# A change to a kernel

A Trainium2 kernel in raw Bass. Each change is traced through the code before it is run; then its result is given, and at the end why.

## The inputs

From the reference program:

~~~python
kernel_name = 'mk_adaln_d1_jaxref_r8_f5c877'
~~~

The reference program's inputs, by name, type and shape:

~~~text
L0_attn_x: float32 [8, 256, 128]
L0_attn_Wq: float32 [16, 128, 64]
L0_attn_Wk: float32 [16, 128, 64]
L0_attn_Wv: float32 [16, 128, 64]
L0_attn_Wp: float32 [1024, 128]
L0_attn_bp: float32 [128]
L0_attn_rel_table: float32 [33, 16]
L0_ffn_Wr: float32 [128, 8]
L0_ffn_br: float32 [8]
L0_ffn_W1: float32 [8, 128, 512]
L0_ffn_b1: float32 [8, 512]
L0_ffn_W2: float32 [8, 512, 128]
L0_ffn_b2: float32 [8, 128]
L0_ffn_gamma: float32 [128]
L0_ffn_beta: float32 [128]
L0_ffn_token_mask: int32 [4, 256]
L0_c: float32 [8, 128]
L0_wmod: float32 [128, 768]
~~~

## The kernel

This version passes the check below. Parts that the changes do not touch are left out, as marked.

~~~python
import concourse.bass as bass
from concourse import mybir
from contextlib import ExitStack
def adaln_attention_moe_kernel(nc, x, Wq, Wk, Wv, Wp, bp, rel_table, Wr, br, W1, b1, W2, b2,
                               gamma, beta, c, wmod, out):
    f32 = mybir.dt.float32
    f32r = mybir.dt.float32r
    bf16 = mybir.dt.bfloat16
    i32 = mybir.dt.int32
    ALU = mybir.AluOpType
    ACT = mybir.ActivationFunctionType
    X = mybir.AxisListType.X
    B, T, C = x.shape
    H, _, D = Wq.shape
    E, _, F = W1.shape
    P = 128
    REL = 16
    NT = B * T // P
    TPB = T // P
    assert (T, C, D, H, TPB) == (256, P, 64, 16, 2)
    CAP = -(-B * T * 5 // (4 * E))
    SLOTS = E * CAP
    TRASH = SLOTS
    NOWHERE = 2 * B * T
    SLOT_TILES = SLOTS // P
    PAIR = 2 * CAP // P
    HALF = CAP % P
    assert 2 * CAP == PAIR * P and 2 * HALF == P
    HG = 4
    NHG = H // HG
    GROUPS = B * NHG
    UNROLL = 2 * NHG
    FT = F // P
    EPS = 1e-5
    NEG = -1e30
    SCALE = float(D) ** -0.5
    BAND = P + T - 1
    BITS = 30
    DIGIT = 3
    ROUNDS = BITS // DIGIT
# ... lines 41 to 47 stand in the diff
        def sb(name, shape, dt=f32, within=ctx):
            return within.enter_context(nc.sbuf_tensor(name, shape, dt))
        def sem(name):
            return ctx.enter_context(nc.semaphore(name))
        mod_dram = nc.dram_tensor("mod_dram", [B, MODS * C], f32, kind="Internal").ap()
        band_dram = nc.dram_tensor("band_dram", [H, BAND], f32, kind="Internal").ap()
        h2_dram = nc.dram_tensor("h2_dram", [B * T, C], f32, kind="Internal").ap()
        ye_dram = nc.dram_tensor("ye_dram", [B * T * 2, C], f32, kind="Internal").ap()
        ident = sb("ident", [P, P])
        xr = sb("xr", [P, NT, C])
        hn = sb("hn", [P, NT + TPB, C])
        mod = sb("mod", [P, B, MODS, C])
# ... lines 60 to 67 left out
        mv = sb("mv", [P, NT, 2])
        rstd = sb("rstd", [P, NT])
        rstd_all = sb("rstd_all", [P, NT])
        NEWTON = 3
        LN2_POOL_LINKS = 2
        nwt = sb("nwt", [P, 3, NT])
# ... lines 74 to 77 left out
        rv = sb("rv", [P, 14, NT])
        M1, M2, BEST, E1, W0, W1_, SL, SL2, SE, SE2, G1, G2, ONEP, SPARE = range(14)
# ... lines 80 to 82 left out
        cand = sb("cand", [P, 1 + CANDS, E], i32)
# ... lines 84 to 107 left out
        h2_cur = sb("h2_cur", [P, TPB, C], f32, attn)
        h2T = sb("h2T", [P, T], f32, attn)
        stats2 = sb("stats2", [P, TPB, 6], f32, attn)
        mv2 = sb("mv2", [P, TPB, 2], f32, attn)
        nw2 = sb("nw2", [P, 4, TPB], f32, attn)
        gtmp = sb("gtmp", [P, 2, TPB, C], f32, attn)
# ... lines 114 to 130 left out
        uT = sb("uT", [P, 2, HG, T], f32, attn)
# ... lines 132 to 139 left out
        y_got = sb("y_got", [P, NT, 2, C])
# ... lines 141 to 147 left out
        ggb = sb("ggb", [P, B, C])
        xgb = sb("xgb", [P, NT, C])
        out_sb = sb("out_sb", [P, NT, C])
        banks = ctx.enter_context(nc.psum_tensor("banks", [P, 8, 512], f32))
        KU, SP_, TP, OB, AUX, HT0 = (0, 1), (2, 3), (4, 5), 6, 7, 2
        ld_x0 = sem("ld_x0")
        ld_x, ld_w, ld_wp, ld_c, ld_mod, ld_tab, ld_small, ld_bias, st_band = (
            sem(n) for n in ("ld_x", "ld_w", "ld_wp", "ld_c", "ld_mod", "ld_tab", "ld_small",
                             "ld_bias", "st_band"))
# ... lines 157 to 175 left out
        oN_ready, h2_made = sem("oN_ready"), sem("h2_made")
        h2T_ready, h2T_copied = sem("h2T_ready"), sem("h2T_copied")
        lg_ready, lg_copied = sem("lg_ready"), sem("lg_copied")
        inv_made = sem("inv_made")
        dve_chain = sem("dve_chain")
        ln2_pool, ln2_dve = sem("ln2_pool"), sem("ln2_dve")
        attn_made, x2_made, norm2_made, h2_kept = (
            sem("attn_made"), sem("x2_made"), sem("norm2_made"), sem("h2_kept"))
# ... lines 184 to 186 left out
        masks_made, prefix_ready = sem("masks_made"), sem("prefix_ready")
        sel_made, pos_ready = sem("sel_made"), sem("pos_ready")
        ld_xe = [sem(f"ld_xe{e}") for e in range(E)]
# ... lines 190 to 196 stand in the diff
        x_ready, x_copied = sem("x_ready"), sem("x_copied")
# ... lines 198 to 203 stand in the diff
        LAG_S, LAG_T, LAG_U, LAG_O = 2, 3, 4, 5
        TRANSPOSES, G_IN_STEP = (0, 1, 2, 3, 8, 9), ((), (8, 9), (10, 11, 12), (13,))
        CONSTS = 9 + CANDS
        W_BANK = (4, 5, 6, 7, 4, 5, 6, 7, 4, 5, 6, 4, 5, 6)
# ... lines 208 to 222 stand in the diff
                return [(t, 0, P) for t in range(whole)] + [(mid, 0, HALF)]
            return [(mid, HALF, P)] + [(t, 0, P) for t in range(mid + 1, PAIR)]
        def flip(ap):
            return ap.rearrange("p (t n) -> p t n", n=P)[:, :, ::-1]
        def heads_of(q):
            k = (q - 4) if q < 8 else (q - 10)
            return slice(k % 2 + 8 * (k // 2), k % 2 + 8 * (k // 2) + 7, 2)
        class Links:
            def __init__(self, eng, chain, base=0, alone=False):
                self.eng, self.chain, self.count, self.alone = eng, chain, base, alone
            def __call__(self, ins):
                self.count = self.count + 1
                ins.then_inc(self.chain, 1)
                self.eng.wait_ge(self.chain, reached(self.eng, self.count) if self.alone else self.count)
        wait_register = {}
        def reached(eng, value):
            if isinstance(value, int):
                return value
            if eng not in wait_register:
                wait_register[eng] = eng.alloc_register("reached")
            eng.reg_mov(wait_register[eng], value)
            eng.wait_ge(id_made, 1)
            return wait_register[eng]
        def pT_part(r, a, k):
            part = pT1[:, r, a, :, :] if k == 2 else pT0[:, r, a, 2 * k:2 * k + 2, :]
            return part.rearrange("p h t -> p (h t)")
        def w_at(at):
            return at // NHG
        def has(at, lag):
            return 0 <= at - lag < GROUPS
        def attention(eng, step):
            for m in range(UNROLL):
                step(m, m, m // NHG)
            with eng.Fori(1, GROUPS // UNROLL) as i:
                for j in range(UNROLL):
                    step(UNROLL * i + j, UNROLL + j, 2 * i + j // NHG)
            for m in range(GROUPS, STEPS):
                step(m, m, m // NHG)
        @block.sync
        def _(sp):
            sp.dma_start(cT[:, :], c.rearrange("b k -> k b"), allow_slow_non_contiguous=True).then_inc(ld_c, 16)
            sp.dma_start(wmod_sb[:, :], wmod).then_inc(ld_mod, 16)
            sp.dma_start(wqk[:, 0, :, :], Wq.rearrange("h c d -> c h d")).then_inc(ld_w, 16)
            sp.dma_start(wqk[:, 1, :, :], Wk.rearrange("h c d -> c h d")).then_inc(ld_w, 16)
            x_tiles = x.rearrange("b (t p) n -> p (b t) n", p=P)
            sp.dma_start(xr[:, TPB:, :], x_tiles[:, TPB:, :]).then_inc(ld_x, 16)
            sp.wait_ge(modrow_made, 1)
            sp.dma_start(mod_dram, modrow[:, :, :].rearrange("b a n -> b (a n)")).then_inc(st_mod, 16)
            sp.wait_ge(band_made, 1)
            sp.dma_start(band_dram, band[:, :]).then_inc(st_band, 16)
            sp.wait_ge(st_mod, 16)
            sp.dma_start(mod[:, 0:2, :, :].rearrange("p b a n -> p b (a n)"), mod_dram[0:2, :].partition_broadcast(P)
                         ).then_inc(ld_mod0, 16)
            sp.wait_ge(st_band, 16)
            sp.dma_start(bias_sb[:, :, :], bass.AP(band_dram.tensor, 0, [[1, P], [BAND, H], [1, T]])
                         ).then_inc(ld_bias, 16)
            sp.dma_start(wv[:, :, :], Wv.rearrange("h c d -> c h d")).then_inc(ld_wp, 16)
            sp.dma_start(wp_sb[:, :, :], Wp.rearrange("(g p) n -> p g n", p=P)).then_inc(ld_wp, 16)
            sp.dma_start(mod[:, 2:, :, :].rearrange("p b a n -> p b (a n)"), mod_dram[2:, :].partition_broadcast(P)
                         ).then_inc(ld_modr, 16)
            for dst, src in ((gamma_bc, gamma), (beta_bc, beta), (br_bc, br)):
                sp.dma_start(dst[:, :], src.partition_broadcast(P)).then_inc(ld_small, 16)
            sp.dma_start(b2_bc[:, :, :], b2.partition_broadcast(P)).then_inc(ld_small, 16)
            sp.dma_start(wr_sb[:, :], Wr).then_inc(ld_small, 16)
            sp.dma_start(b1_sb[:, :, :], b1.rearrange("e (f p) -> p e f", p=P), allow_slow_non_contiguous=True).then_inc(ld_small, 16)
            sp.wait_ge(zero_set, 1)
            sp.dma_start(ye_dram.rearrange("(p a) n -> p a n", p=P),
                         zeros[:, :].unsqueeze(1).to_broadcast([P, 2 * NT, C])).then_inc(zero_st, 16)
            sp.wait_ge(h2_kept, B)
            sp.dma_start(h2_dram.rearrange("(t p) n -> p t n", p=P), hn[:, 0:NT, :]).then_inc(st_h2, 16)
            sp.wait_ge(lg_copied, B + 1)
# ... lines 294 to 309 stand in the diff
            nc.gpsimd.memset(ones_bf[:, :], 1.0).then_inc(const_made, 1)
            pool.wait_ge(id_set, 1)
            nc.gpsimd.affine_select(out=ident[:, :], in_=ident[:, :], compare_op=ALU.not_equal,
# ... lines 313 to 315 left out
            nc.gpsimd.memset(h2_cur[:, :, :], 0.0).then_inc(h2_made, 1)
# ... lines 317 to 335 left out
            t_, s_ = nc.gpsimd.tensor_tensor, nc.gpsimd.tensor_scalar
            def input_of(b):
                links = Links(pool, hn_chain, 4 * (b - 1))
                hb, xb = hn[:, 2 * b:2 * b + TPB, :], xr[:, 2 * b:2 * b + TPB, :]
                def each(ap):
                    return ap[:, 2 * b:2 * b + TPB].unsqueeze(2).to_broadcast([P, TPB, C])
                links(t_(hb, xb, each(mv[:, :, 0]), op=ALU.subtract))
                links(t_(hb, hb, each(rstd[:, :]), op=ALU.mult))
                links(t_(hb, hb, both(mod[:, b, CA, :]), op=ALU.mult))
                links(t_(hb, hb, both(mod[:, b, SA, :]), op=ALU.add))
            def step(m, at, w):
                if at == 0:
                    pool.wait_ge(stats_made, 1)
                    pool.wait_ge(ld_mod0, 16)
# ... lines 350 to 356 stand in the diff
                if at % NHG == 2 and late:
                    xb = xr[:, bass.ds(2 * b, TPB), :]
                    pool.wait_ge(attn_made, reached(pool, b + 1))
                    links(t_(gtmp[:, 1, :, :], gtmp[:, 0, :, :], mods(GA), op=ALU.mult))
                    t_(xb, xb, gtmp[:, 1, :, :], op=ALU.add).then_inc(x2_made, 1)
                if has(at, LAG_S):
                    n, r = m - LAG_S, at % 2
                    for k, (lo, hi) in enumerate(((0, P), (P, P + T))):
                        pool.wait_ge(inv_made, reached(pool, 2 * n + k + 1))
                        part = S2[:, r, :, lo:hi]
                        t_(part, part, rowinv[:, r, HG * k:HG * k + HG].unsqueeze(2)
                           .to_broadcast([P, HG, hi - lo]), op=ALU.mult).then_inc(normed, 1)
                if at % NHG == 0 and has(at, 0):
                    pool.wait_ge(hT_copied, reached(pool, w + 1))
                    if w_at(at) >= 2:
                        pool.wait_ge(s_ready, reached(pool, 3 * (m - 5) + 3))
                    for k in (HI, LO):
                        nc.gpsimd.tensor_copy(hTq[:, w_at(at) % 2, k, :].rearrange("p (t n) -> p t n", n=P),
                                              flip(hTk[:, w_at(at) % 2, k, :].bitcast(f32))).then_inc(hTq_made, 1)
                if at < B - 1:
                    input_of(at + 1)
                if at == B - 1:
                    nc.gpsimd.memset(hn[:, NT:, :], 0.0).then_inc(hn_chain, 4)
                if at % NHG == 3 and late:
                    links.count = LN2_POOL_LINKS * b + 1
                    pool.wait_ge(h2T_ready, reached(pool, w - 1))
                    pool.wait_ge(norm2_made, reached(pool, b + 1))
                    links(t_(gtmp[:, 1, :, :], gtmp[:, 0, :, :], mods(CB), op=ALU.mult))
                    t_(h2_cur[:, :, :], gtmp[:, 1, :, :], mods(SB), op=ALU.add).then_inc(h2_made, 1)
                    pool.wait_ge(h2_made, reached(pool, b + 2))
                    nc.gpsimd.tensor_copy(hn[:, bass.ds(2 * b, TPB), :], h2_cur[:, :, :]).then_inc(h2_kept, 1)
            attention(pool, step)
            pool.wait_ge(ld_small, 16 * 6)
            def per_batch(ap):
                return ap.unsqueeze(1).to_broadcast([P, B, C])
            t_(ggb[:, :, :], mod[:, :, GB, :], per_batch(gamma_bc[:, :]), op=ALU.mult).then_inc(ggb_made, 1)
            t_(out_sb[:, 0:B, :], mod[:, :, GB, :], per_batch(beta_bc[:, :]), op=ALU.mult).then_inc(ggb_made, 1)
            pool.wait_ge(ggb_made, 2)
            t_(xgb[:, :, :].rearrange("p (b t) n -> p b t n", t=TPB),
               xr[:, :, :].rearrange("p (b t) n -> p b t n", t=TPB),
               out_sb[:, 0:B, :].unsqueeze(2).to_broadcast([P, B, TPB, C]), op=ALU.add).then_inc(ggb_made, 1)
            pool.wait_ge(tiles_known, 1)
            for a in range(2):
                t_(tile_val[:, :, :, a, :], tile_is[:, :, :, :], each_slot_tile(digit[:, a, :, :]), op=ALU.mult
# ... lines 401 to 403 left out
            for q in range(E // 2):
                for t in range(PAIR):
                    nc.gpsimd.indirect_dma_start(
                        out=xe_sb[:, q, t, :], out_offset=None, in_=h2_dram,
                        in_offset=bass.IndirectOffsetOnAxis(ap=token_of[:, 1, PAIR * q + t:PAIR * q + t + 1], axis=0),
                        bounds_check=B * T - 1, oob_is_err=False).then_inc(ld_xe[2 * q + (t > PAIR // 2)], 16)
            pool.wait_ge(row_made, 1)
            pool.wait_ge(zero_st, 16)
            for q in range(E // 2):
                for t in range(PAIR):
                    pool.wait_ge(y_copied, 4 * q + (1, 1, 3, 4, 4)[t])
                    nc.gpsimd.indirect_dma_start(
                        out=ye_dram, out_offset=bass.IndirectOffsetOnAxis(
# ... lines 417 to 425 stand in the diff
            act.dma_start(tabT[:, :], rel_table.rearrange("r h -> h r"), allow_slow_non_contiguous=True).then_inc(ld_tab, 16)
            act.dma_start(bp_bc[:, :], bp.partition_broadcast(P)).then_inc(ld_tab, 16)
            act.wait_ge(ld_c, 16)
            nc.scalar.activation(silu[:, 0, :], cT[:, :], ACT.Exp, scale=-1.0).then_inc(silu_exp, 1)
            def weights_out(q):
# ... lines 431 to 435 left out
                else:
                    dst = A_r[:, HI, heads_of(q), :] if q < 8 else G[:, heads_of(q), :]
                    nc.scalar.activation(dst, src.rearrange("p (g n) -> p g n", g=4), ACT.Copy,
                                         scale=SCALE if q < 8 else 1.0).then_inc(wt_high if q < 8 else g_copied, 1)
            for q in range(8):
                weights_out(q)
            def step(m, at, w):
                def exps(ks):
# ... lines 444 to 446 left out
                    for k in ks:
                        h = k % HG
                        part = S2[:, r, h, P:P + T] if k // HG else S2[:, r, h, 0:P]
                        act.wait_ge(biased, 2 * HG * n + k + 1)
                        nc.scalar.activation(part, part, ACT.Exp, scale=-1.0,
                                             bias=rowmin[:, r, k:k + 1],
# ... lines 453 to 490 left out
                if at % NHG == 0 and 2 <= w_at(at) < B + 2:
# ... lines 492 to 496 left out
            nc.scalar.activation(rv[:, E1, :], rv[:, SPARE, :], ACT.Exp).then_inc(e1_made, 1)
            for e in range(E):
                for f in range(FT):
                    act.wait_ge(f_ready, FT * e + f + 1)
                    if e >= 2:
                        act.wait_ge(y_ready, e - 1)
# ... lines 503 to 519 stand in the diff
            pe.wait_ge(const_made, CONSTS)
            pe.wait_ge(id_made, 1)
            def weights(q):
# ... lines 523 to 527 left out
                elif q < 8:
# ... lines 529 to 534 left out
                for g in range(4):
                    out_ = banks[:, W_BANK[q], g * P:(g + 1) * P]
                    if q in TRANSPOSES:
                        gg = 4 * (q % 2) + g
                        last = tr(out_, w_[:, 2 * gg:2 * gg + 2, :].rearrange("p h d -> p (h d)"), ident[:, :])
                        continue
                    h = range(H)[heads_of(q)][g]
                    lo = D * (h % 2)
                    l, r = (wkT, wqT) if q < 8 else (wvT, wp_sb)
                    last = mm(out_, l[lo:lo + D, h // 2, :], r[lo:lo + D, h // 2, :], start=True, stop=True)
# ... lines 545 to 547 left out
            for k, (lo, hi) in enumerate(((0, 512), (512, MODS * C))):
                mm(banks[0:B, k, 0:hi - lo], silu[:, 1, :], wmod_sb[:, lo:hi],
# ... lines 550 to 560 left out
            def step(m, at, w):
# ... lines 562 to 611 left out
                def h2_transposed(here):
                    if not here or at % NHG or w_at(at) < 2:
                        return
                    pe.wait_ge(h2_made, w - 1)
# ... lines 616 to 619 left out
                    last.then_inc(h2T_ready, 1)
# ... lines 621 to 630 left out
                if at % NHG == 1 and w_at(at) >= 2:
                    pe.wait_ge(oT_copied, w - 1)
                    pe.wait_ge(lg_copied, w - 1)
# ... lines 634 to 650 left out
                if at % NHG == 2 and w_at(at) < B:
                    pe.wait_ge(hcur_made, w + 2)
                    pe.wait_ge(hT_copied, w + 1)
                    if w_at(at) >= 2:
                        pe.wait_ge(attn_made, w - 1)
# ... lines 656 to 692 left out
            def prefix(bank, mask):
                out_ = banks[:, bank, 0:NT * E].rearrange("p (t e) -> p t e", e=E)
# ... lines 695 to 715 left out
            def expert_in(e):
                q, tiles = e // 2, range(PAIR // 2 + 1) if e % 2 == 0 else range(PAIR // 2 + 1, PAIR)
                pe.wait_ge(ld_xe[e], 16 * len(tiles))
                if e >= 2:
                    pe.wait_ge(x_copied, e - 1)
                for t in tiles:
                    last = tr(banks[:, e % 2, (t - tiles[0]) * P:(t - tiles[0] + 1) * P], xe_sb[:, q, t, :], ident[:, :])
                last.then_inc(x_ready, 1)
            def first(e):
# ... lines 725 to 732 left out
            def second(e):
# ... lines 734 to 737 left out
                for k, (tile, first_row, end_row) in enumerate(y_tiles(e)):
                    lo = tile * P + first_row - CAP * (e % 2)
                    for f in range(FT):
                        last = mm(banks[first_row:end_row, 6 + e % 2, k * C:(k + 1) * C],
                                  gT[:, e % 2, f, lo:lo + end_row - first_row], w2_sb[:, e, f, :],
                                  start=f == 0, stop=f == FT - 1)
                last.then_inc(y_ready, 1)
            for e in range(E + 1):
                if e < E:
                    expert_in(e)
                    first(e)
                if e >= 1:
                    second(e - 1)
        @block.vector
# ... lines 752 to 771 stand in the diff
            v.tensor_tensor(silu[:, 1, :], cT[:, :], silu[:, 2, :], op=ALU.mult).then_inc(silu_made, 1)
            dve.wait_ge(mod_ready, 2)
            rows = modrow[:, :, :].rearrange("b a n -> b (a n)")
            v.tensor_copy(rows[:, 0:512], banks[0:B, 0, :])
            link(v.tensor_copy(rows[:, 512:MODS * C], banks[0:B, 1, 0:MODS * C - 512]))
            gates, scales = modrow[:, GA:MODS:GB - GA, :], modrow[:, CA:MODS:CB - CA, :]
            link(v.tensor_scalar(scales, scales, 1.0, None, op0=ALU.add))
            link(v.tensor_scalar(gsign[:, :, :], gates, 0.0, 2.0, op0=ALU.is_ge, op1=ALU.mult))
            link(v.scalar_tensor_tensor(gates, gates, -1.0, gates, op0=ALU.mult, op1=ALU.max))
            link(v.tensor_scalar(gates, gates, 0.25, None, op0=ALU.max))
            v.scalar_tensor_tensor(gates, gsign[:, :, :], -1.0, gates, op0=ALU.add, op1=ALU.mult
# ... lines 783 to 786 left out
            link(v.tensor_copy(band[:, 0:far], tabT[:, 0:1].to_broadcast([H, far])))
            v.tensor_copy(band[:, far:far + REL + 1], tabT[:, 0:REL + 1]).then_inc(band_made, 1)
            def statistics(lo, hi, out_):
                for t in range(lo, hi):
                    last = v.bn_stats(stats[:, t, :], xr[:, t, :])
                link(last)
# ... lines 793 to 799 stand in the diff
            v.tensor_copy(rstd[:, :], rstd_all[:, :]).then_inc(stats_made, 1)
            def weight_low(q):
                dve.wait_ge(wt_high, q - 3)
                v.scalar_tensor_tensor(A_r[:, LO, heads_of(q), :],
                                       banks[:, W_BANK[q], :].rearrange("p (g n) -> p g n", g=4),
                                       SCALE, A_r[:, HI, heads_of(q), :].bitcast(f32),
                                       op0=ALU.mult, op1=ALU.subtract).then_inc(wt_low, 1)
            dve.wait_ge(ld_mod0, 16)
            for t in range(TPB):
                last = v.tensor_scalar(hn[:, t, :], xr[:, t, :], mv[:, t, 0:1], rstd_all[:, t:t + 1],
                                       op0=ALU.subtract, op1=ALU.mult)
            link(last)
            link(v.tensor_tensor(hn[:, 0:TPB, :], hn[:, 0:TPB, :], both(mod[:, 0, CA, :]), op=ALU.mult))
            v.tensor_tensor(h_cur[:, :, :], hn[:, 0:TPB, :], both(mod[:, 0, SA, :]), op=ALU.add
                            ).then_inc(hcur_made, 1)
            for q in range(4, 8):
                weight_low(q)
            dve.wait_ge(hT_ready, 1)
            v.tensor_copy(hTk[:, 0, HI, :], banks[:, HT0, 0:T]).then_inc(hTk_high, 1)
# ... lines 819 to 849 stand in the diff
                        return
                    n, r, g = m - LAG_S, at % 2, (at - LAG_S) % NHG
                    if at - LAG_S >= 2 and k == 0:
                        dve.wait_ge(t_ready, 3 * (m - 4) + 3)
                    bank = SP_[(3 * at + k) % 2]
                    dve.wait_ge(s_ready, reached(dve, 3 * n + k + 1))
# ... lines 856 to 861 left out
                    for src, dst, row, col in parts:
                        v.tensor_tensor_reduce(out=dst, in0=src, in1=row, scale=-1.0, scalar=3e38,
                                               op0=ALU.add, op1=ALU.min,
                                               accum_out=rowmin[:, r, col:col + 1]).then_inc(biased, 1)
                def low(dst, src, high):
                    return v.tensor_tensor(dst, src, high.bitcast(f32), op=ALU.subtract)
# ... lines 868 to 874 left out
                def inverse(k):
                    if not has(at, LAG_S):
                        return
                    n, r, part = m - LAG_S, at % 2, slice(HG * k, HG * k + HG)
                    dve.wait_ge(expd, 2 * HG * n + HG * (k + 1))
                    v.reciprocal(rowinv[:, r, part], rowsum[:, r, part]).then_inc(inv_made, 1)
                new = at % NHG == 2 and w_at(at) < B
                par = (w_at(at) + 1) % 2
                if new:
# ... lines 884 to 886 left out
                    v.tensor_copy(h_cur[:, :, :], hn[:, bass.ds(2 * (w + 1), TPB), :]).then_inc(hcur_made, 1)
                if at == LAG_S:
                    dve.wait_ge(ld_bias, 16)
                if at == 2 * NHG - 1:
# ... lines 891 to 925 stand in the diff
                        dve.wait_ge(hTq_made, 2 * w)
                        dve.wait_ge(k_ready, 2 * (m - 3) + 2)
                    v.tensor_copy(hTk[:, par, HI, :], banks[:, AUX, 0:T]).then_inc(hTk_high, 1)
                if has(at, 0):
                    for k in range(2):
                        dve.wait_ge(k_high, 2 * m + k + 1)
# ... lines 932 to 939 stand in the diff
                if at % NHG == 0 and w_at(at) >= 2:
                    dve.wait_ge(lg_ready, w - 1)
                    v.tensor_tensor(lg[:, bass.ds(2 * (w - 2), TPB), :],
                                    banks[:, AUX, T:T + TPB * E].rearrange("p (t e) -> p t e", t=TPB),
                                    br_bc[:, :].unsqueeze(1).to_broadcast([P, TPB, E]),
                                    op=ALU.add).then_inc(lg_copied, 1)
            attention(dve, step)
            dve.wait_ge(lg_copied, B + 1)
            dve.wait_ge(h2_kept, B)
# ... lines 949 to 951 left out
            def tok(k):
                return rv[:, k, :]
            def tok_e(k):
                return rv[:, k, :].unsqueeze(2).to_broadcast([P, NT, E])
            def best_expert(src, m_, oh):
                link(v.tensor_reduce(tok(m_), src, axis=X, op=ALU.max))
                link(v.tensor_tensor(r(SCORE), src, tok_e(m_), op=ALU.is_equal))
                link(v.tensor_tensor(r(TMP), r(SCORE), r(LOWFIRST), op=ALU.mult))
# ... lines 960 to 962 left out
            link(v.scalar_tensor_tensor(r(LG2), r(OH1), -3e38, lg[:, TPB:, :], op0=ALU.mult, op1=ALU.add))
# ... lines 964 to 966 left out
            v.tensor_tensor(tok(SPARE), tok(M2), tok(M1), op=ALU.subtract).then_inc(top_made, 1)
            link(v.scalar_tensor_tensor(r(SCORE), r(OH1), -1.0, r(OH2), op0=ALU.add, op1=ALU.add))
            dve.wait_ge(e1_made, 1)
            link(v.tensor_scalar(tok(ONEP), tok(E1), 1.0, None, op0=ALU.add))
            link(v.reciprocal(tok(W0), tok(ONEP)))
            link(v.tensor_tensor(tok(W1_), tok(E1), tok(W0), op=ALU.mult))
            link(v.tensor_tensor(tmps, both_oh, rv[:, W0:W1_ + 1, :].unsqueeze(3).to_broadcast([P, 2, NT, E]),
                                 op=ALU.mult))
            link(v.tensor_tensor(r(TMP), r(TMP), r(TMP2), op=ALU.add))
            link(v.tensor_tensor(r(KEY), r(SCORE), r(TMP), op=ALU.add))
            SEARCH_LINKS = 5
            with dve.Fori(0, ROUNDS // ROUND_UNROLL) as i:
                linked = Links(dve, search_chain, SEARCH_LINKS * ROUND_UNROLL * i)
                for u in range(ROUND_UNROLL):
# ... lines 981 to 983 left out
                    for k in range(2):
                        part = slice(k * NT // 2, (k + 1) * NT // 2)
# ... lines 986 to 1026 left out
            for c4 in range(2 * NT // 4):
                k, t = divmod(4 * c4, NT)
                v.tensor_tensor(lane_is[:, k, t:t + 4, :],
                                slot_f[:, 1, k, t:t + 4].unsqueeze(2).to_broadcast([P, 4, P]),
                                lane_iota[:, :].unsqueeze(1).to_broadcast([P, 4, P]), op=ALU.is_equal
# ... lines 1032 to 1035 left out
            link(v.scalar_tensor_tensor(held[:, 0, :], high, 2.0 * P, held[:, 1, :], op0=ALU.mult, op1=ALU.add))
            link(v.tensor_scalar(token_of[:, 0, :], held[:, 0, :], -1.0, 0.0, op0=ALU.add, op1=ALU.max))
            v.tensor_scalar(token_of[:, 1, :], token_of[:, 0, :], 1, None, op0=ALU.logical_shift_right
                            ).then_inc(token_made, 1)
            link(v.tensor_scalar(held[:, 1, :], held[:, 0, :], 0.5, NOWHERE + 1.0, op0=ALU.is_lt, op1=ALU.mult))
            v.scalar_tensor_tensor(row_of[:, :], held[:, 0, :], -1.0, held[:, 1, :], op0=ALU.add, op1=ALU.add
                                   ).then_inc(row_made, 1)
            link(v.tensor_tensor(tmps, both_oh, twice(SEL), op=ALU.mult))
            link(v.tensor_reduce(rv[:, SE:SE2 + 1, :], tmps, axis=X, op=ALU.add))
            v.tensor_tensor(rv[:, G1:G2 + 1, :], rv[:, W0:W1_ + 1, :], rv[:, SE:SE2 + 1, :], op=ALU.mult
                            ).then_inc(gates_made, 1)
            dve.wait_ge(gates_made, 1)
            for e in range(E + 1):
                if e < E:
                    lo, hi = (0, PAIR // 2 + 1) if e % 2 == 0 else (PAIR // 2 + 1, PAIR)
                    dve.wait_ge(x_ready, e + 1)
                    v.tensor_copy(xeT[:, e // 2, lo * P:hi * P], banks[:, e % 2, 0:(hi - lo) * P]).then_inc(x_copied, 1)
                if e >= 1:
# ... lines 1054 to 1056 left out
                    tiles = y_tiles(d)
                    for ks in ((0, 1), (2,)) if d % 2 == 0 else ((0,), (1, 2)):
                        tile, first_row, end_row = tiles[ks[0]]
                        v.tensor_tensor(y_sb[first_row:end_row, d // 2, tile:tile + len(ks), :],
                                        bank[first_row:end_row, ks[0]:ks[-1] + 1, :],
# ... lines 1062 to 1116 stand in the diff
_OUTS = [((8, 256, 128), 'float32')]
def kernel(**inputs):
    import numpy as _np
    import concourse.bacc as _bacc
    from concourse import mybir as _mybir
    from concourse.bass_utils import run_bass_kernel_spmd as _run
# ... lines 1123 to 1128 left out
    for i, (shape, dtype) in enumerate(_OUTS):
        dt = _mybir.dt.from_np(_np.dtype(dtype))
        args.append(nc.dram_tensor(f"out_{i}_dram", shape, dt, kind="ExternalOutput").ap())
    adaln_attention_moe_kernel(nc, *args)
    r = _run(nc, [arrays], core_ids=[0])
    got = tuple(r.results[0][f"out_{i}_dram"] for i in range(len(_OUTS)))
    return got[0]
~~~

## The check

Each version is built for the chip and then run in the instruction-level simulator with its race detector on. The run must end, and the outputs must be finite and agree with the reference within bounds. A version can fail by a data race, a semaphore race, a deadlock, NaN or inf, wrong values, a read of memory that it has not written, or a refusal by the build. The simulator fills memory that was never written with NaN and refuses most reads of bytes that still belong to an earlier tile.

## Change 1, to the kernel above

~~~diff
--- before.py
+++ after.py
@@ -41,7 +41,8 @@
     CANDS = 2 ** DIGIT - 1
     ROUND_UNROLL = 5
     MODS = 6
-    OUT_CHUNKS = 4
+    CHUNKS = ((0, 6), (6, 10), (10, 14), (14, 16))
+    LAST = len(CHUNKS) - 1
     SA, CA, GA, SB, CB, GB = range(MODS)
     ctx = ExitStack()
     with ctx:
@@ -190,7 +191,7 @@
         st_h2, y_sent = sem("st_h2"), sem("y_sent")
         tiles_known, val_made, lanes_made = sem("tiles_known"), sem("val_made"), sem("lanes_made")
         held_ready, token_made, row_made = sem("held_ready"), sem("token_made"), sem("row_made")
-        ld_y = [sem(f"ld_y{s}") for s in range(OUT_CHUNKS)]
+        ld_y = [sem(f"ld_y{s}") for s in range(len(CHUNKS))]
         ggb_made, gates_made, fin_gated, fin_main, fin_chain, fin_stats, fin_norm, scaled_pool, scaled_dve = (
             sem(n) for n in ("ggb_made", "gates_made", "fin_gated", "fin_main", "fin_chain", "fin_stats",
                              "fin_norm", "scaled_pool", "scaled_dve"))
@@ -198,6 +199,7 @@
         f_ready, gelu_done = sem("f_ready"), sem("gelu_done")
         y_ready, y_copied = sem("y_ready"), sem("y_copied")
         out_made, last_made, st_out = sem("out_made"), sem("last_made"), sem("st_out")
+        last_norm = sem("last_norm")
         block = ctx.enter_context(nc.Block())
         def both(ap):
             return ap.unsqueeze(1).to_broadcast([P, TPB, C])
@@ -208,15 +210,14 @@
         STEPS = GROUPS + 2 * NHG + 1
         def each_slot_tile(ap):
             return ap.unsqueeze(3).to_broadcast([P, 2, NT, SLOT_TILES])
-        def to_output(eng, tensor_tensor, s, scaled, made):
-            n = NT // OUT_CHUNKS
-            tiles, bs = slice(n * s, n * (s + 1)), slice(n * s // TPB, n * (s + 1) // TPB)
-            part = hn[:, tiles, :].rearrange("p (b t) n -> p b t n", t=TPB)
-            eng.wait_ge(fin_norm, n * (s + 1))
-            tensor_tensor(part, part, ggb[:, bs, :].unsqueeze(2).to_broadcast([P, n // TPB, TPB, C]),
-                          op=ALU.mult).then_inc(scaled, 1)
-            eng.wait_ge(scaled, s % (OUT_CHUNKS - 1) + 1)
-            tensor_tensor(out_sb[:, tiles, :], hn[:, tiles, :], xgb[:, tiles, :], op=ALU.add).then_inc(made, 1)
+        def to_output(eng, tensor_tensor, s, normed_, scaled, made):
+            lo, hi = CHUNKS[s]
+            part = hn[:, lo:hi, :].rearrange("p (b t) n -> p b t n", t=TPB)
+            eng.wait_ge(*normed_)
+            tensor_tensor(part, part, ggb[:, lo // TPB:hi // TPB, :].unsqueeze(2)
+                          .to_broadcast([P, (hi - lo) // TPB, TPB, C]), op=ALU.mult).then_inc(scaled, 1)
+            eng.wait_ge(scaled, s % LAST + 1)
+            tensor_tensor(out_sb[:, lo:hi, :], hn[:, lo:hi, :], xgb[:, lo:hi, :], op=ALU.add).then_inc(made, 1)
         def y_tiles(e):
             whole, mid = PAIR // 2, PAIR // 2
             if e % 2 == 0:
@@ -294,16 +295,17 @@
             sp.dma_start(w1_sb[:, :, :], W1.rearrange("e c f -> c e f")).then_inc(ld_w1, 16)
             sp.dma_start(w2_sb[:, :, :, :], W2.rearrange("e (f p) c -> p e f c", p=P)).then_inc(ld_w2, 16)
             sp.wait_ge(y_sent, 16 * PAIR * E // 2)
-            n = NT // OUT_CHUNKS
             by_token = ye_dram.rearrange("(t p k) n -> p t k n", p=P, k=2)
-            for s in range(OUT_CHUNKS):
-                sp.dma_start(y_got[:, n * s:n * (s + 1), :, :], by_token[:, n * s:n * (s + 1), :, :]
-                             ).then_inc(ld_y[s], 16)
-            for s in range(OUT_CHUNKS):
-                sp.wait_ge(*((out_made, s + 1) if s < OUT_CHUNKS - 1 else (last_made, 1)))
-                sp.dma_start(out.rearrange("b (t p) n -> p (b t) n", p=P)[:, n * s:n * (s + 1), :],
-                             out_sb[:, n * s:n * (s + 1), :]).then_inc(st_out, 16)
-            sp.wait_ge(st_out, 16 * OUT_CHUNKS)
+            for s, (lo, hi) in enumerate(CHUNKS):
+                sp.dma_start(y_got[:, lo:hi, :, :], by_token[:, lo:hi, :, :]).then_inc(ld_y[s], 16)
+            out_tiles = out.rearrange("b (t p) n -> p (b t) n", p=P)
+            for s, (lo, hi) in enumerate(CHUNKS):
+                if s < LAST:
+                    sp.wait_ge(out_made, s + 1)
+                else:
+                    sp.wait_ge(last_made, 1)
+                sp.dma_start(out_tiles[:, lo:hi, :], out_sb[:, lo:hi, :]).then_inc(st_out, 16)
+            sp.wait_ge(st_out, 16 * len(CHUNKS))
         @block.gpsimd
         def _(pool):
             nc.gpsimd.memset(ident[:, :], 0.0).then_inc(id_set, 1)
@@ -350,7 +352,7 @@
                 if at == 1:
                     pool.wait_ge(ld_modr, 16)
                 b = w - 2
-                late = w_at(at) >= 2
+                late = 2 <= w_at(at) <= B
                 links = Links(pool, ln2_pool, LN2_POOL_LINKS * b, alone=True)
                 def mods(k):
                     return mod[:, bass.ds(b, 1), k, :].to_broadcast([P, TPB, C])
@@ -417,9 +419,8 @@
                             ap=row_of[:, PAIR * q + t:PAIR * q + t + 1], axis=0),
                         in_=y_sb[:, q, t, :], in_offset=None, bounds_check=NOWHERE - 1, oob_is_err=False
                     ).then_inc(y_sent, 16)
-            n = NT // OUT_CHUNKS
-            for s in range(OUT_CHUNKS - 1):
-                to_output(pool, t_, s, scaled_pool, out_made)
+            for s in range(LAST):
+                to_output(pool, t_, s, (fin_norm, CHUNKS[s][1]), scaled_pool, out_made)
         @block.scalar
         def _(act):
             act.dma_start(xr[:, 0:TPB, :], x[0].rearrange("(t p) n -> p t n", p=P)).then_inc(ld_x0, 16)
@@ -503,17 +504,16 @@
                     nc.scalar.activation(gT[:, e % 2, f, :], banks[:, 2 + f, 0:CAP], ACT.Gelu,
                                          bias=b1_sb[:, e, f:f + 1]).then_inc(gelu_done, 1)
             act.wait_ge(gates_made, 1)
-            n = NT // OUT_CHUNKS
-            for t in range(NT):
-                if t % n == 0:
-                    act.wait_ge(ld_y[t // n], 16)
-                nc.scalar.activation(y_got[:, t, 1, :], y_got[:, t, 1, :], ACT.Identity,
-                                     scale=rv[:, G2, t:t + 1]).then_inc(fin_gated, 1)
-            for t in range(NT):
-                if t % n == 0:
-                    act.wait_ge(fin_stats, t // n + 1)
-                nc.scalar.activation(hn[:, t, :], hn[:, t, :], ACT.Identity, scale=rstd[:, t:t + 1],
-                                     bias=rv[:, SPARE, t:t + 1]).then_inc(fin_norm, 1)
+            for s, (lo, hi) in enumerate(CHUNKS):
+                act.wait_ge(ld_y[s], 16)
+                for t in range(lo, hi):
+                    nc.scalar.activation(y_got[:, t, 1, :], y_got[:, t, 1, :], ACT.Identity,
+                                         scale=rv[:, G2, t:t + 1]).then_inc(fin_gated, 1)
+            for s, (lo, hi) in enumerate(CHUNKS[:LAST]):
+                act.wait_ge(fin_stats, s + 1)
+                for t in range(lo, hi):
+                    nc.scalar.activation(hn[:, t, :], hn[:, t, :], ACT.Identity, scale=rstd[:, t:t + 1],
+                                         bias=rv[:, SPARE, t:t + 1]).then_inc(fin_norm, 1)
         @block.tensor
         def _(pe):
             mm, tr = nc.tensor.matmul, nc.tensor.transpose
@@ -752,20 +752,23 @@
         def _(dve):
             v = nc.vector
             link = Links(dve, dve_chain)
-            def rsqrt_ops(out_, z, a, var, variance):
-                stt, ts = v.scalar_tensor_tensor, v.tensor_scalar
-                yield lambda: ts(var, variance, EPS, None, op0=ALU.add)
-                yield lambda: ts(a.bitcast(i32), var.bitcast(i32), 1, None, op0=ALU.logical_shift_right)
-                yield lambda: ts(z.bitcast(i32), a.bitcast(i32), -1.0, float(0x5f3759df),
-                                 op0=ALU.mult, op1=ALU.add)
-                for k in range(NEWTON):
-                    yield lambda k=k: stt(a, z, 0.25 ** k, z, op0=ALU.mult, op1=ALU.mult)
-                    yield lambda: v.tensor_tensor(a, a, var, op=ALU.mult)
-                    yield lambda: stt(z, a, -3.0, z, op0=ALU.add, op1=ALU.mult)
-                yield lambda: ts(out_, z, (-0.5) ** NEWTON, None, op0=ALU.mult)
-            def rsqrt(linked, out_, var, n):
-                for op in rsqrt_ops(out_, nwt[:, 1, 0:n], nwt[:, 2, 0:n], nwt[:, 0, 0:n], var):
-                    linked(op())
+            RSQRT_STEPS = 4 + 3 * NEWTON
+            def rsqrt_step(j, out_, z, a, var, variance):
+                if j == 0:
+                    return v.tensor_scalar(var, variance, EPS, None, op0=ALU.add)
+                if j == 1:
+                    return v.tensor_scalar(a.bitcast(i32), var.bitcast(i32), 1, None, op0=ALU.logical_shift_right)
+                if j == 2:
+                    return v.tensor_scalar(z.bitcast(i32), a.bitcast(i32), -1.0, float(0x5f3759df),
+                                           op0=ALU.mult, op1=ALU.add)
+                k, part = divmod(j - 3, 3)
+                if k == NEWTON:
+                    return v.tensor_scalar(out_, z, (-0.5) ** NEWTON, None, op0=ALU.mult)
+                if part == 0:
+                    return v.scalar_tensor_tensor(a, z, 0.25 ** k, z, op0=ALU.mult, op1=ALU.mult)
+                if part == 1:
+                    return v.tensor_tensor(a, a, var, op=ALU.mult)
+                return v.scalar_tensor_tensor(z, a, -3.0, z, op0=ALU.add, op1=ALU.mult)
             dve.wait_ge(silu_exp, 1)
             link(v.tensor_scalar(silu[:, 1, :], silu[:, 0, :], 1.0, None, op0=ALU.add))
             link(v.reciprocal(silu[:, 2, :], silu[:, 1, :]))
@@ -793,7 +796,8 @@
                 for t in range(lo, hi):
                     last = v.bn_aggr(mv[:, t, :], stats[:, t, :])
                 link(last)
-                rsqrt(link, out_, mv[:, lo:hi, 1], hi - lo)
+                for j in range(RSQRT_STEPS):
+                    link(rsqrt_step(j, out_, nwt[:, 1, lo:hi], nwt[:, 2, lo:hi], nwt[:, 0, lo:hi], mv[:, lo:hi, 1]))
             dve.wait_ge(ld_x0, 16)
             dve.wait_ge(ld_x, 16)
             statistics(0, NT, rstd_all[:, :])
@@ -819,31 +823,32 @@
             dve.wait_ge(hTk_high, 1)
             v.tensor_tensor(hTk[:, 0, LO, :], banks[:, HT0, 0:T], hTk[:, 0, HI, :].bitcast(f32),
                             op=ALU.subtract).then_inc(hT_copied, 1)
-            def ln2_ops(b):
-                yield lambda: [v.bn_stats(stats2[:, t, :], xr[:, bass.ds(2 * b + t, 1), :]) for t in range(TPB)][-1]
-                yield lambda: [v.bn_aggr(mv2[:, t, :], stats2[:, t, :]) for t in range(TPB)][-1]
-                yield from rsqrt_ops(nw2[:, 1, :], nw2[:, 1, :], nw2[:, 2, :], nw2[:, 3, :], mv2[:, :, 1])
-                yield lambda: [v.tensor_scalar(gtmp[:, 0, t, :], xr[:, bass.ds(2 * b + t, 1), :],
-                                               mv2[:, t, 0:1], nw2[:, 1, t:t + 1],
-                                               op0=ALU.subtract, op1=ALU.mult) for t in range(TPB)][-1]
-            LN2_OPS = 7 + 3 * NEWTON
-            ln2_left = {}
-            def ln2(at, w, count=1):
-                if at % NHG < 2 or w_at(at) < 2:
+            LN2_STEPS = 3 + RSQRT_STEPS
+            PLACES = 10
+            def ln2(at, w, place):
+                k = PLACES * (at % NHG - 2) + place
+                if at % NHG < 2 or w_at(at) < 2 or k >= LN2_STEPS:
                     return
-                b, key = w - 2, at // NHG
-                if key not in ln2_left:
-                    ln2_left[key] = list(ln2_ops(b))
-                for _ in range(count):
-                    done = LN2_OPS - len(ln2_left[key])
-                    if done == LN2_OPS:
-                        return
-                    if done == 0:
-                        dve.wait_ge(x2_made, reached(dve, b + 1))
-                    else:
-                        dve.wait_ge(ln2_dve, reached(dve, (LN2_OPS - 1) * b + done))
-                    last = ln2_left[key].pop(0)()
-                    last.then_inc(norm2_made if done == LN2_OPS - 1 else ln2_dve, 1)
+                b = w - 2
+                if k == 0:
+                    dve.wait_ge(x2_made, reached(dve, b + 1))
+                    for t in range(TPB):
+                        last = v.bn_stats(stats2[:, t, :], xr[:, bass.ds(2 * b + t, 1), :])
+                    last.then_inc(ln2_dve, 1)
+                    return
+                dve.wait_ge(ln2_dve, reached(dve, (LN2_STEPS - 1) * b + k))
+                if k == 1:
+                    for t in range(TPB):
+                        last = v.bn_aggr(mv2[:, t, :], stats2[:, t, :])
+                    last.then_inc(ln2_dve, 1)
+                elif k < LN2_STEPS - 1:
+                    rsqrt_step(k - 2, nw2[:, 1, :], nw2[:, 1, :], nw2[:, 2, :], nw2[:, 3, :], mv2[:, :, 1]
+                               ).then_inc(ln2_dve, 1)
+                else:
+                    for t in range(TPB):
+                        last = v.tensor_scalar(gtmp[:, 0, t, :], xr[:, bass.ds(2 * b + t, 1), :],
+                                               mv2[:, t, 0:1], nw2[:, 1, t:t + 1], op0=ALU.subtract, op1=ALU.mult)
+                    last.then_inc(norm2_made, 1)
             def step(m, at, w):
                 def bias(k):
                     if not has(at, LAG_S):
@@ -891,35 +896,40 @@
                     dve.wait_ge(ld_small, 16 * 6)
                 bias(0)
                 bias(1)
-                ln2(at, w)
+                ln2(at, w, 0)
                 if at % NHG == 1 and has(at, 0):
                     if w_at(at) >= 2:
                         dve.wait_ge(u_ready, 2 * (m - 6) + 2)
                     v.tensor_copy(h_r[:, w_at(at) % 2, HI, :, :], h_cur[:, :, :]).then_inc(hr_high, 1)
                 bias(2)
-                ln2(at, w)
+                ln2(at, w, 1)
                 if at % NHG == 1 and has(at, 0):
                     dve.wait_ge(hr_high, w + 1)
                     low(h_r[:, w_at(at) % 2, LO, :, :], h_cur[:, :, :], h_r[:, w_at(at) % 2, HI, :, :]
                         ).then_inc(hr_low, 1)
-                ln2(at, w)
+                ln2(at, w, 2)
                 t_low(0)
-                ln2(at, w)
+                ln2(at, w, 3)
                 inverse(0)
-                ln2(at, w)
+                ln2(at, w, 4)
                 t_low(1)
                 if at % NHG == 0 and w_at(at) >= 2:
                     dve.wait_ge(h2T_ready, w - 1)
                     v.tensor_copy(h2T[:, :], banks[:, AUX, 0:T]).then_inc(h2T_copied, 1)
-                ln2(at, w)
+                ln2(at, w, 5)
                 inverse(1)
                 if at % NHG == 1 and w_at(at) >= 2:
                     dve.wait_ge(oN_ready, w - 1)
                     v.tensor_tensor(gtmp[:, 0, :, :],
                                     banks[:, AUX, T:2 * T].rearrange("p (t n) -> p t n", t=TPB),
                                     both(bp_bc[:, :]), op=ALU.add).then_inc(attn_made, 1)
+                    if w_at(at) == B + 1:
+                        xb = xr[:, NT - TPB:, :]
+                        dve.wait_ge(attn_made, B)
+                        link(v.tensor_tensor(gtmp[:, 1, :, :], gtmp[:, 0, :, :], both(mod[:, B - 1, GA, :]), op=ALU.mult))
+                        v.tensor_tensor(xb, xb, gtmp[:, 1, :, :], op=ALU.add).then_inc(x2_made, 1)
                 t_low(2)
-                ln2(at, w)
+                ln2(at, w, 6)
                 if new:
                     dve.wait_ge(hT_ready, w + 2)
                     if w_at(at) >= 1:
@@ -932,8 +942,20 @@
                         part = [kT[:, at % 2, a, 2 * k:2 * k + 2, :].rearrange("p h t -> p (h t)")
                                 for a in (HI, LO)]
                         low(part[LO], banks[:, KU[k], :], part[HI]).then_inc(k_copied, 1)
-                        ln2(at, w)
-                ln2(at, w, LN2_OPS if at % NHG == 3 else 1)
+                        ln2(at, w, 7 + k)
+                else:
+                    ln2(at, w, 7)
+                    ln2(at, w, 8)
+                ln2(at, w, 9)
+                if at % NHG == 3 and w_at(at) == B + 1:
+                    dve.wait_ge(norm2_made, B)
+                    dve.wait_ge(h2T_ready, B)
+                    dve.wait_ge(h2_kept, B - 1)
+                    link(v.tensor_tensor(gtmp[:, 1, :, :], gtmp[:, 0, :, :], both(mod[:, B - 1, CB, :]), op=ALU.mult))
+                    v.tensor_tensor(h2_cur[:, :, :], gtmp[:, 1, :, :], both(mod[:, B - 1, SB, :]), op=ALU.add
+                                    ).then_inc(h2_made, 1)
+                    dve.wait_ge(h2_made, B + 1)
+                    v.tensor_copy(hn[:, NT - TPB:NT, :], h2_cur[:, :, :]).then_inc(h2_kept, 1)
                 if new:
                     dve.wait_ge(hTk_high, w + 2)
                     low(hTk[:, par, LO, :], banks[:, AUX, 0:T], hTk[:, par, HI, :]).then_inc(hT_copied, 1)
@@ -1062,55 +1084,57 @@
                                         b2_bc[first_row:end_row, d, :].unsqueeze(1)
                                         .to_broadcast([end_row - first_row, len(ks), C]), op=ALU.add
                                         ).then_inc(y_copied, 1)
-            n = NT // OUT_CHUNKS
-            def chunk_sums(s):
-                part = slice(n * s, n * (s + 1))
-                ts = range(n * s, n * (s + 1))
+            MAIN = 4
+            def rstd_steps(s, first, end):
+                part = slice(*CHUNKS[s])
+                for j in range(first, end):
+                    if j == 0:
+                        dve.wait_ge(fin_main, MAIN * s + 4)
+                    else:
+                        dve.wait_ge(fin_chain, RSQRT_STEPS * s + j)
+                    if j < RSQRT_STEPS:
+                        rsqrt_step(j, rstd[:, part], nwt[:, 1, part], nwt[:, 2, part], nwt[:, 0, part],
+                                   mv[:, part, 1]).then_inc(fin_chain, 1)
+                    else:
+                        v.scalar_tensor_tensor(rv[:, SPARE, part], mv[:, part, 0], -1.0, rstd[:, part],
+                                               op0=ALU.mult, op1=ALU.mult).then_inc(fin_stats, 1)
+            for s, (lo, hi) in enumerate(CHUNKS):
+                places = 3 * (hi - lo) + 1
+                def between(place):
+                    if s > 0:
+                        n = RSQRT_STEPS + 1
+                        rstd_steps(s - 1, n * place // places, n * (place + 1) // places)
                 dve.wait_ge(ld_y[s], 16)
-                for t in ts:
+                for i, t in enumerate(range(lo, hi)):
                     last = v.scalar_tensor_tensor(hn[:, t, :], y_got[:, t, 0, :], rv[:, G1, t:t + 1],
                                                   hn[:, t, :], op0=ALU.mult, op1=ALU.add)
-                    if t < ts[-1]:
-                        yield
-                last.then_inc(fin_main, 1)
-                yield
-                dve.wait_ge(fin_main, 4 * s + 1)
-                dve.wait_ge(fin_gated, n * (s + 1))
-                v.tensor_tensor(hn[:, part, :], hn[:, part, :], y_got[:, part, 1, :], op=ALU.add).then_inc(fin_main, 1)
-                yield
-                dve.wait_ge(fin_main, 4 * s + 2)
-                for t in ts:
+                    if t == hi - 1:
+                        last.then_inc(fin_main, 1)
+                    between(i)
+                dve.wait_ge(fin_gated, hi)
+                dve.wait_ge(fin_main, MAIN * s + 1)
+                v.tensor_tensor(hn[:, lo:hi, :], hn[:, lo:hi, :], y_got[:, lo:hi, 1, :], op=ALU.add).then_inc(fin_main, 1)
+                between(hi - lo)
+                dve.wait_ge(fin_main, MAIN * s + 2)
+                for i, t in enumerate(range(lo, hi)):
                     last = v.bn_stats(stats[:, t, :], hn[:, t, :])
-                    if t < ts[-1]:
-                        yield
-                last.then_inc(fin_main, 1)
-                yield
-                dve.wait_ge(fin_main, 4 * s + 3)
-                for t in ts:
+                    if t == hi - 1:
+                        last.then_inc(fin_main, 1)
+                    between(hi - lo + 1 + i)
+                dve.wait_ge(fin_main, MAIN * s + 3)
+                for i, t in enumerate(range(lo, hi)):
                     last = v.bn_aggr(mv[:, t, :], stats[:, t, :])
-                    if t < ts[-1]:
-                        yield
-                last.then_inc(fin_main, 1)
-                yield
-            def chunk_rstd(s):
-                part = slice(n * s, n * (s + 1))
-                ops = list(rsqrt_ops(rstd[:, part], nwt[:, 1, part], nwt[:, 2, part], nwt[:, 0, part], mv[:, part, 1]))
-                dve.wait_ge(fin_main, 4 * s + 4)
-                for k, op in enumerate(ops):
-                    op().then_inc(fin_chain, 1)
-                    yield
-                    dve.wait_ge(fin_chain, len(ops) * s + k + 1)
-                v.scalar_tensor_tensor(rv[:, SPARE, part], mv[:, part, 0], -1.0, rstd[:, part],
-                                       op0=ALU.mult, op1=ALU.mult).then_inc(fin_stats, 1)
-                yield
-            for s in range(OUT_CHUNKS + 1):
-                sums = chunk_sums(s) if s < OUT_CHUNKS else iter(())
-                steps = chunk_rstd(s - 1) if s >= 1 else iter(())
-                running = [sums, steps]
-                while running:
-                    running = [g for g in running if next(g, sums) is None]
+                    if t == hi - 1:
+                        last.then_inc(fin_main, 1)
+                    between(2 * (hi - lo) + 1 + i)
+            rstd_steps(LAST, 0, RSQRT_STEPS)
+            dve.wait_ge(fin_chain, RSQRT_STEPS * (LAST + 1))
+            for t in range(*CHUNKS[LAST]):
+                last = v.tensor_scalar(hn[:, t, :], hn[:, t, :], mv[:, t, 0:1], rstd[:, t:t + 1],
+                                       op0=ALU.subtract, op1=ALU.mult)
+            last.then_inc(last_norm, 1)
             dve.wait_ge(ggb_made, 3)
-            to_output(dve, v.tensor_tensor, OUT_CHUNKS - 1, scaled_dve, last_made)
+            to_output(dve, v.tensor_tensor, LAST, (last_norm, 1), scaled_dve, last_made)
 _INS = ['L0_attn_x', 'L0_attn_Wq', 'L0_attn_Wk', 'L0_attn_Wv', 'L0_attn_Wp', 'L0_attn_bp',
         'L0_attn_rel_table', 'L0_ffn_Wr', 'L0_ffn_br', 'L0_ffn_W1', 'L0_ffn_b1', 'L0_ffn_W2',
         'L0_ffn_b2', 'L0_ffn_gamma', 'L0_ffn_beta', 'L0_c', 'L0_wmod']
~~~

### Trace

1. Inventory of the diff, in order.
 - Constants: `OUT_CHUNKS = 4` becomes `CHUNKS` (0-6, 6-10, 10-14, 14-16) with `LAST = 3`. `ld_y` is sized from it.
 - New semaphore `last_norm`; `to_output` takes its awaited pair.
 - SP: `y_got` loads and `out` stores by chunk.
 - Pool: `late = 2 <= w_at(at) <= B`; final `to_output` loop over 3 chunks.
 - ACT: gating by chunk, normalising only chunks 0 to 2.
 - DVE: `rsqrt_ops` becomes `rsqrt_step`; `statistics` uses `nwt[:, k, lo:hi]`; `ln2` is placed by number.
 - DVE: the last batch's `xr`, `gtmp`, `h2_cur` and `hn` work moves here from Pool.
 - DVE tail: `rstd_steps`, `between`, `last_norm`.

2. Chunks: 6+4+4+2 = 16 = NT, and every bound is even, so the `(b t)` split with t=2 holds. `s % LAST + 1` gives 1, 2, 3 on `scaled_pool` and 3 % 3 + 1 = 1 on `scaled_dve`. Each has one incrementing engine. Stores wait `out_made` 1, 2, 3 and `last_made` 1. `st_out` ends at 64.

3. `rsqrt_step`: `RSQRT_STEPS` = 4+9 = 13. j=3..11 gives k=0..2 with parts 0..2; j=12 gives k=3 = `NEWTON`, the output step. The old generator had the same 3+9+1 operations in that order, so the arithmetic is unchanged.

4. `ln2`: `LN2_STEPS` = 16, equal to the old `7 + 3 * NEWTON`. At `at % NHG == 2`, places 0..9 give k=0..9; at 3, places 0..5 give k=10..15. Places 7 and 8 are called either in the `has(at, 0)` loop or in its `else`. `ln2_dve` gets 15 increments per batch: for b=0, k=1 waits 1; for b=1, k=1 waits 16; for b=7, k=15 waits 120. No count is skipped.

5. Step ranges: `GROUPS` = 32, `STEPS` = 41. The hardware loop covers m=8..31 with `w_at` 2 or 3; the epilogue has at=32..40. The moved code needs `w_at(at) == B + 1` = 9, so at=36..39, b=7. In the loop `w_at` never reaches 9, so it is emitted once.

6. DVE at step 37: `attn_made` reaches 8 and `dve.wait_ge(attn_made, B)` is met. Is `gtmp[:, 1]` free of Pool's batch 6 read? Pool's `h2_cur` add of step 35 raises `h2_made` to 8 (the memset gave 1). PE waits `w - 1` = 8 at step 36 and raises `h2T_ready`, which DVE waited for at 8 in its step 36. That closes it. `mod` batch 7 was loaded under `ld_modr`; Pool waited for it before any `x2_made`, and DVE waited `x2_made` 7, so the load is ordered as well.

7. DVE at step 39: waits are `norm2_made` 8, `h2T_ready` 8 and `h2_kept` 7. The last covers Pool's copy out of `h2_cur` for b=6. Then `h2_made` becomes 9 and `h2_kept` 8; PE at step 40 waits `h2_made` 9, and SP waits `h2_kept` 8. The semaphores now raised by two engines have Pool's increments ordered before DVE's by these waits. No deadlock appears.

8. Who reads `xr[:, 14:16, :]` after the new DVE write `v.tensor_tensor(xb, xb, gtmp[:, 1, :, :], op=ALU.add).then_inc(x2_made, 1)`? DVE's own `ln2` at k=0 waits `x2_made` 8. The other reader is Pool, after `attention(pool, step)`: `t_(xgb[...], xr[:, :, :]..., out_sb[:, 0:B, :]...)`, which covers all 16 tiles.

9. Pool's waits before that read. With the new `late`, step 35 is the last late step: it waits `h2T_ready` 7, `norm2_made` 7, `h2_made` 8. From step 36 to 40: `late` is false; `has(at, LAG_S)` needs at < 34, false; `has(at, 0)` needs at < 32, false; `input_of` belongs to at < 7. So nothing waits. Then come `ld_small` 96, raised by early SP loads, and `ggb_made` 2, raised by Pool itself. `tiles_known` comes only after the `xgb` operation.

10. Could one of these imply DVE's step 37? `norm2_made` 7 is raised by DVE in step 35 (k=15), two steps earlier. `h2_made` 8 is Pool's own. The SP loads behind `ld_small` are issued before `zero_set` and `h2_kept`, so they carry nothing from step 37. Before the change, Pool itself made the batch 7 update and then waited `norm2_made` 8, which DVE raises only after the batch's `x2_made`. That wait went with the narrowed `late`, and no other took its place.

11. Consequence: Pool's `xgb` read of `xr[:, 14:16, :]` and DVE's add into the same bytes are on different engines with no path between them. The Trainium skill's overview says the engines run in parallel and synchronise only through semaphores. DVE's add needs the batch 7 projection (`oN_ready` 8) through PE, while Pool is free after step 35 and two `ggb`/`out_sb` products. The read may come before, during or after the write; a read before it also leaves `xgb` without the attention residual.

12. Tail, briefly. `between` divides 14 operations over `places` = 13, 13 and 7 (s=1, 2, 3), the last place being 3*(hi-lo) = `places - 1`; each sum ends at 14. `rstd_steps` waits `fin_main` 4s+4 and `fin_chain` 13s+j; for s=3 the final wait is 52 = 13*4. ACT waits `fin_stats` 1..3, and Pool waits `fin_norm` 6, 10, 14. DVE normalises tiles 14 and 15 after `fin_chain` 52 and raises `last_norm`. `out_sb` tile 14 is written by DVE after `ggb_made` 3. Nothing fails here.

13. Weighing: the counts, the numbered `ln2` and the chunked tail hold. The one fault is the missing order between DVE's last `x2_made` write and Pool's `xgb` read of `xr`. The absence of a path holds on every schedule, so the race detector should meet it before any output is compared. Wrong values could follow but come later in rank.

Verdict before the run: it fails with a data race (chance of passing: 4 in 100).

### Result

The version failed with a data race.

~~~text
RaceCondition: Single-core race (core 0)
WRITE(ggb) without proper synchronization with prior op READ(uT) which is PE instruction #1685, but this WRITE is only synchronized with PE instructions through #1666.
Prior Instruction I-3140 :  PE Matmult out=[dt.float32@banks_set+3072:[[4096, 128], [1, 256]]] in=[dt.float32@uT_set+1536:[[2048, 128], [1, 256]], dt.float32@G_set+1792:[[2048, 128], [1, 128]]] start_tensor_calc=False stop_tensor_calc=False tile_size=(128, 128) tile_position=(0, 0) 
Current Instruction I-516 :  PL TensorTensor wait:S[ld_small]>=96 out=[dt.float32@ggb_set:[[1024, 128], [1, 1024]]] in=[dt.float32@mod_set+640:[[6144, 128], [768, 8], [1, 128]], dt.float32@gamma_bc_set:[[128, 128], [0, 8], [1, 128]]] op=AluOpType.mult  update:S[ggb_made]++1
~~~

## Trying a fix

Step 10 names the lost wait on `norm2_made` 8. The write to `ggb`, likely over the space of `uT`, is ordered only through PE #1666, so it races with PE #1685's read. Waiting for `h2_kept` at `B` before `ggb` covers both this and the `xr` read; just before `xgb` would be too late.

~~~diff
--- before.py
+++ after.py
@@ -389,4 +389,5 @@
                     nc.gpsimd.tensor_copy(hn[:, bass.ds(2 * b, TPB), :], h2_cur[:, :, :]).then_inc(h2_kept, 1)
             attention(pool, step)
+            pool.wait_ge(h2_kept, B)
             pool.wait_ge(ld_small, 16 * 6)
             def per_batch(ap):
~~~

Pool raises `h2_kept` to 7 and DVE raises it to 8 at step 39, after `norm2_made` 8 and `h2T_ready` 8. The wait therefore follows the last `xr` and `gtmp` work and PE's `uT` reads. DVE needs nothing from Pool beyond the attention loop, so no cycle appears. The remaining risk is a second race in the moved work or the chunked tail; the recounted semaphores make that unlikely. Chance of passing: 88 in 100.

The patched version passed the check.

The pass confirms that one wait before `ggb` removes the reported race and leaves no other that the check finds; the patched version was not run on a chip. The patch cures the fault and undoes no line of the change. It holds Pool's `ggb` and `out_sb` products back until DVE has raised `h2_kept` to 8 at step 39. The sentence that DVE needs nothing from Pool beyond the attention loop is too wide: the tail has `dve.wait_ge(ggb_made, 3)`. It holds for DVE's work up to `h2_kept` 8, and that is enough to exclude a cycle through the new wait. The message itself shows that `ggb` and `uT` share space, since it pairs a write to one with a read of the other; the end of the scope is left out. The PE lines that raise `oN_ready` after the `uT` reads are also left out, so that link rests on the names and on the passing run. The `xgb` race was not run alone.

## Why change 1 failed

The rule, from the message, is that a write over bytes another engine reads must be ordered after that read. The Trainium skill's overview says engines run in parallel and meet only through semaphores, so a chip could overwrite `uT` before PE reads it. Before the change, Pool waited for `attn_made` 8 at step 38. DVE raised that only after `oN_ready` 8, and this protected the `ggb` write.

The trace in hindsight. The verdict of a data race was right, with the lost Pool wait as its cause, but the pair that the trace named differs from the reported one. Steps 9 and 10 decided it: Pool has nothing tied to the last batch after step 35. Step 13 is false in "The one fault is the missing order between DVE's last `x2_made` write and Pool's `xgb` read of `xr`": the earlier `ggb` write over `uT` races too, and it is the pair reported. Step 11 passed by it as "two `ggb`/`out_sb` products". The `xr` race follows from the printed code but was not reported; the patched version does not have it, since `h2_kept` 8 comes after DVE's step 37 add. Its pass also bears out, for the simulator, the counts of steps 2 to 7 and 12.

To carry over. When work moves from one engine to another, list the waits that leave with it. Then check everything the old engine does next, including writes to buffers allocated over a closed scope, for an order against the other engines' last accesses to the same bytes: a write against their reads and writes, a read against their writes.
